# A change to a kernel

A Trainium2 kernel in raw Bass. Each change is traced through the code before it is run; then its result is given, and at the end why.

## The inputs

From the reference program:

~~~python
kernel_name = 'mk_gps_d4_gnn_r16_3df359'
~~~

The reference program's inputs, by name, type and shape:

~~~text
x: float32 [512, 768]
src: int32 [16384]
dst: int32 [16384]
L0_gnn_W1: float32 [768, 6144]
L0_gnn_a_src1: float32 [8, 768]
L0_gnn_a_dst1: float32 [8, 768]
L0_gnn_b1: float32 [6144]
L0_gnn_W2: float32 [6144, 768]
L0_gnn_a_src2: float32 [1, 768]
L0_gnn_a_dst2: float32 [1, 768]
L0_gnn_b2: float32 [768]
L0_mix_ln1_g: float32 [768]
L0_mix_ln1_b: float32 [768]
L0_mix_qkv_w: float32 [768, 2304]
L0_mix_qkv_b: float32 [2304]
L0_mix_w_orf: float32 [12, 64, 384]
L0_mix_proj_w: float32 [768, 768]
L0_mix_proj_b: float32 [768]
L0_mix_ln2_g: float32 [768]
L0_mix_ln2_b: float32 [768]
L0_mix_fc1_w: float32 [768, 3072]
L0_mix_fc1_b: float32 [3072]
L0_mix_fc2_w: float32 [3072, 768]
L0_mix_fc2_b: float32 [768]
L0_ffn_input_ids: int32 [1, 128]
L0_ffn_gate_w: float32 [768, 8]
L0_ffn_gate_bias: float32 [8]
L0_ffn_w1: float32 [8, 768, 192]
L0_ffn_w2: float32 [8, 192, 768]
L0_ffn_w3: float32 [8, 768, 192]
L0_ffn_w1s: float32 [768, 192]
L0_ffn_w2s: float32 [192, 768]
L0_ffn_w3s: float32 [768, 192]
L1_gnn_W1: float32 [768, 768]
L1_gnn_a_src1: float32 [8, 96]
L1_gnn_a_dst1: float32 [8, 96]
L1_gnn_b1: float32 [768]
L1_gnn_W2: float32 [768, 768]
L1_gnn_a_src2: float32 [1, 768]
L1_gnn_a_dst2: float32 [1, 768]
L1_gnn_b2: float32 [768]
L1_mix_ln_gamma: float32 [768]
L1_mix_ln_beta: float32 [768]
L1_mix_w_qkv: float32 [2304, 768]
L1_mix_w_proj: float32 [768, 768]
L1_mix_b_proj: float32 [768]
L1_ffn_fc1_w: float32 [192, 768]
L1_ffn_fc1_b: float32 [192]
L1_ffn_fc2_w: float32 [768, 192]
L1_ffn_fc2_b: float32 [768]
L1_ffn_gate_pair: float32 [6, 2, 768]
L1_ffn_atom_in_w: float32 [5, 192, 768]
L1_ffn_atom_in_b: float32 [5, 192]
L1_ffn_atom_out_w: float32 [5, 768, 192]
L1_ffn_atom_out_b: float32 [5, 768]
L1_ffn_balance_bias: float32 [6, 2]
L2_gnn_W: float32 [768, 768]
L2_gnn_b: float32 [768]
L2_mix_Wq: float32 [768, 768]
L2_mix_bq: float32 [768]
L2_mix_Wk: float32 [768, 768]
L2_mix_bk: float32 [768]
L2_mix_Wv: float32 [768, 768]
L2_mix_bv: float32 [768]
L2_mix_Wo: float32 [768, 768]
L2_mix_bo: float32 [768]
L2_ffn_shared_gate: float32 [768, 1536]
L2_ffn_shared_up: float32 [768, 1536]
L2_ffn_shared_down: float32 [1536, 768]
L2_ffn_routed_gate: float32 [3, 768, 1536]
L2_ffn_routed_up: float32 [3, 768, 1536]
L2_ffn_routed_down: float32 [3, 1536, 768]
L2_ffn_router_w: float32 [768, 3]
L2_ffn_routing_bias: float32 [3]
L3_gnn_W: float32 [768, 768]
L3_gnn_b: float32 [768]
L3_mix_qkv_w: float32 [768, 2304]
L3_mix_qkv_b: float32 [2304]
L3_mix_proj_w: float32 [768, 768]
L3_mix_proj_b: float32 [768]
L3_mix_fc1_w: float32 [768, 3072]
L3_mix_fc1_b: float32 [3072]
L3_mix_fc2_w: float32 [3072, 768]
L3_mix_fc2_b: float32 [768]
L3_mix_ln1_w: float32 [768]
L3_mix_ln1_b: float32 [768]
L3_mix_ln2_w: float32 [768]
L3_mix_ln2_b: float32 [768]
L3_ffn_router_w: float32 [768, 8]
L3_ffn_w1: float32 [8, 768, 192]
L3_ffn_b1: float32 [8, 192]
L3_ffn_w2: float32 [8, 192, 768]
L3_ffn_b2: float32 [8, 768]
~~~

## The kernel

This version passes the check below. Parts that the changes do not touch are left out, as marked.

~~~python
from contextlib import ExitStack, contextmanager
import concourse.bass as bass
import numpy as np
from concourse import mybir
F32 = mybir.dt.float32
F32R = mybir.dt.float32r
BF16 = mybir.dt.bfloat16
I32 = mybir.dt.int32
I16 = mybir.dt.int16
ALU = mybir.AluOpType
ACT = mybir.ActivationFunctionType
AX_X = mybir.AxisListType.X
P = 128
N = 512
D = 768
KC = D // P
NT = N // P
# ... lines 18 to 22 left out
GAT = 8
# ... lines 24 to 39 left out
COL = {}
# ... lines 41 to 49 left out
class Side:
# ... lines 51 to 53 left out
    def due(self, sem, k=1):
        n = self.seen[sem.name] = self.seen.get(sem.name, 0) + k
        return n if self.i is None else self.i * self.per.get(sem.name, 0) + n
    def coming(self, sem):
        n = self.seen.get(sem.name, 0) + 1
        return n if self.i is None else self.i * self.per.get(sem.name, 0) + n
    def step(self, ins):
        ins.then_inc(self.own, 1)
        self.eng.wait_ge(self.own, self.due(self.own))
    @contextmanager
    def loop(self, what, n):
        key = f"{what}/{self.name}"
        self.per = self.events.get(key, {})
        before, held = dict(self.seen), dict(self.pending)
# ... lines 68 to 120 left out
def build(nc, t, out, only=None, LOOP_EVENTS={}):
# ... lines 122 to 129 left out
    ctx = ExitStack()
    with ctx:
        def sb(name, shape, dt=F32, where=ctx):
            return where.enter_context(nc.sbuf_tensor(name, shape, dt))
        def sem(name):
            return ctx.enter_context(nc.semaphore(name))
        raw = sb("raw", [P, 2, 3, KC, P])
        w_hi = sb("w_hi", [P, 2, 3, KC, P], F32R)
        w_lo = sb("w_lo", [P, 2, 3, KC, P], F32R)
# ... lines 139 to 144 stand in the diff
        exp_02, head_f, exp_1 = ((sb(f"{n}_0", [P, KC, N]), sb(f"{n}_1", [P, KC, N])) for n in ("exp_02", "head_f", "exp_1"))
        with ExitStack() as s:
            x_n = sb("x_n", [P, NT, D], F32R, s)
        w1_ring = sb("w1_ring", [P, 4, D])
        u_all = sb("u_all", [P, KC, 2 * GAT])
        u_hi = sb("u_hi", [P, KC, 2 * GAT], F32R)
        u_lo = sb("u_lo", [P, KC, 2 * GAT], F32R)
        ident_r = sb("ident_r", [P, P], F32R)
        row = sb("row", [P, N])
        rows = sb("rows", [P, 2, D])
# ... lines 155 to 159 left out
        counts = sb("counts", [P, NT, N], I16)
        no_edge = sb("no_edge", [P, NT, N], BF16)
        junk = sb("junk", [1, 16])
        ident = sb("ident", [P, P])
        ones = sb("ones", [P, P])
# ... lines 165 to 167 left out
        al = sb("al", [P, 2, NT, GAT])
        gat_v = sb("gat_v", [P, 4, NT, GAT])
        gat_r = sb("gat_r", [P, 2, NT, 8])
        gat_inv = sb("gat_inv", [P, 2, NT])
        with ExitStack() as s:
            e_hi = sb("e_hi", [P, NT, N], F32R, s)
            e_lo = sb("e_lo", [P, NT, N], F32R, s)
        with ExitStack() as s:
            edge_w = [sb(f"edge_w{u}", [P, NT, N], F32, s) for u in range(2)]
# ... lines 177 to 191 left out
        with ExitStack() as s:
            k_n = sb("k_n", [P, 2, NT, P], F32, s)
            v_n = sb("v_n", [P, 2, NT, P + 2], F32, s)
            q_t = sb("q_t", [P, 2, N], F32, s)
# ... lines 196 to 198 left out
        with ExitStack() as s:
            gate_s = sb("gate_s", [P, 12, NT, 8], F32, s)
            comb_n = sb("comb_n", [P, NT, 16], F32, s)
            with ExitStack() as s2:
                comb_t = sb("comb_t", [16, N], F32, s2)
                sel = sb("sel", [16, 3 * D], F32, s2)
                sel_now = sb("sel_now", [16, D], F32, s2)
            with ExitStack() as s2:
# ... lines 207 to 211 left out
        ps = ctx.enter_context(nc.psum_tensor("ps", [P, 8, N], F32))
        scr_n = scr[:, :, :].rearrange("p k n -> p (k n)").rearrange("p (m d) -> p m d", m=NT)
        hidden = exp_1[0]
# ... lines 215 to 231 stand in the diff
            n = W1_EARLY + slot + slot // 4
            return [m for m in ((n, n + 1) if slot % 4 == 3 else (n,)) if m < GAT * KC]
        def v_at(group, m):
            u = 4 * group + m
            v = w1_ring[:, :, :].rearrange("p a d -> p (a d)")[:, u * 396:u * 396 + 396] if u < 7 else scr[:, 2, 0:396]
            return v.rearrange("p (h c) -> p h c", h=6)
        head_n = [v[:, :, :].rearrange("p k n -> p (k n)")[:, 0:2 * GAT * C2].rearrange(
            "p (m h c) -> p m h c", m=2, h=GAT) for v in head_f]
        loaded, edges_in, rows_in, sel_in = (sem(n) for n in ("loaded", "edges_in", "rows_in", "sel_in"))
        orf_in = [sem(f"orf_in{b}") for b in range(2)]
        k2_made, q2_made = sem("k2_made"), sem("q2_made")
        setup_done = sem("setup_done")
        hot_made, hot_used = sem("hot_made"), sem("hot_used")
        pool_done = sem("pool_done")
        raw_in = [sem(f"raw_in{b}") for b in range(6)]
        w_high, w_split, w_used = sem("w_high"), sem("w_split"), sem("w_used")
        raw_used = sem("raw_used")
        tile_for = {"act": sem("tile_for_act"), "dve": sem("tile_for_dve")}
        bank_free = {r: [sem(f"bank_free_by_{r}{b}") for b in range(8)] for r in ("act", "dve")}
        act_to_dve, act_to_pe = sem("act_to_dve"), sem("act_to_pe")
        dve_to_act, dve_to_pe = sem("dve_to_act"), sem("dve_to_pe")
        rows_free, orf_free = sem("rows_free"), sem("orf_free")
        act_own, dve_own = sem("act_own"), sem("dve_own")
# ... lines 255 to 260 stand in the diff
        logits_out, row_terms, row_sets = sem("logits_out"), sem("row_terms"), sem("row_sets")
        exps_merged, inv_made = sem("exps_merged"), sem("inv_made")
# ... lines 263 to 265 left out
        def _(sp):
# ... lines 267 to 272 left out
            for n, (first, count, whole, before) in enumerate(stretches):
# ... lines 274 to 277 left out
                freed, freed_turns = raw_used if whole else w_split, before + count
                with sp.Fori(1, count) as i:
                    for b in range(6):
                        sp.wait_ge(freed, i * 6 + (before * 6 + b - 5))
                        load(i + first, b)
        @block.gpsimd
        def _(pool):
# ... lines 285 to 288 left out
            pool.iota(iota[:, :], pattern=[[1, N]], base=0, channel_multiplier=0).then_inc(setup_done, 1)
            pool.memset(ones[:, :], 1.0).then_inc(setup_done, 1)
# ... lines 291 to 309 left out
        def _(pe):
# ... lines 311 to 316 left out
            def done(mm, b, reader):
                mm.then_inc(tile_for[reader], 1)
                S.pending[b] = reader
# ... lines 320 to 426 left out
            def norm(since=None):
# ... lines 428 to 437 left out
                for j in range(KC):
                    pe.wait_ge(act_to_pe, S.due(act_to_pe))
# ... lines 440 to 448 left out
            def first_norm(e):
# ... lines 450 to 457 left out
                if e % 2 == 0 and 0 <= j < KC:
                    if j == 0:
                        use(7)
                    pe.wait_ge(act_to_pe, S.due(act_to_pe))
# ... lines 462 to 503 left out
            def x_to_nodes(units):
                for u in units:
                    half, w = divmod(u, KC)
# ... lines 507 to 709 left out
            def experts(X, what, n, per_chunk):
                def expert(first):
                    turn_t(X, "act", normed, last=False)
                    if first:
                        combine_rows()
                    pe.wait_ge(dve_to_pe, S.due(dve_to_pe))
                    if not per_chunk:
                        use(6)
                        done(pe.matmul(ps[:, 6], sel_now[:, 0:P], comb_t[:, :], start=True, stop=True), 6, "dve")
                    for g in range(2):
                        for j in range(3):
                            blocks()
                            f = 3 * g + j
                            tile_t(f, g, j, X, "dve")
                            if per_chunk:
                                use(6)
                                done(pe.matmul(ps[:, 6], sel_now[:, f * P:f * P + P], comb_t[:, :], start=True, stop=True),
                                     6, "dve")
                            blocks_used(1, False)
                    turn_t(H, "dve", chunks_due())
                expert(True)
                with S.loop(what, n - 1):
                    expert(False)
# ... lines 733 to 770 left out
            def gat_logits():
                pe.wait_ge(u_split, S.due(u_split))
                use(6)
                for k in range(KC):
                    pe.wait_ge(dve_to_pe, plain[k])
                    mm = mm3(ps[0:2 * GAT, 6], u_hi[:, k], u_lo[:, k], A[0][:, k], A[1][:, k], k == 0, k == KC - 1)
# ... lines 777 to 782 left out
            def gat_source(h):
# ... lines 784 to 787 left out
                done(pe.matmul(ps[:, b], gat_sel[0:16, h], row[0:16, :], start=True, stop=True), b, "dve")
            def gat_targets(half, b):
                pe.wait_ge(row_terms, half + 1)
                use(b)
                for m in range(NT):
                    mm = pe.transpose(ps[0:8, b, m * P:m * P + P], gat_r[:, half, m], ident[:, :])
                done(mm, b, "dve")
            def gat_head_rows(h):
                pe.wait_ge(row_sets, h // 4 + 1)
                for r in range(2):
                    b = (6 if h % 2 else 2) + r
                    use(b)
                    if owed[0]:
# ... lines 801 to 813 stand in the diff
                            mm = mm3(ps[:, b, 0:384].rearrange("p (j c) -> p j c", j=3), A[0][:, k, c], A[1][:, k, c],
                                     w_hi[:, g, :, k], w_lo[:, g, :, k], k == 0, k == KC - 1)
# ... lines 816 to 818 left out
            def gat_product(h):
                b = h % 2
                use(b)
                for k in range(NT):
                    pe.wait_ge(dve_to_pe, S.due(dve_to_pe))
                for m in range(NT):
                    for k in range(NT):
                        mm = pe.matmul(ps[:, b, m * P:m * P + C2], e_one[h % 4](k)[:, m * P:m * P + P],
                                       head_n[k // 2][:, k % 2, h], start=k == 0, stop=k == NT - 1, skip_group_check=True)
                done(mm, b, "dve")
                S.pending[b] = "act"
# ... lines 830 to 897 left out
            if part("mix1"):
                since = linear_attention(B, "attention1")
                gat_logits()
                def beside_projection(f, half=False):
                    if (f, half) == (4, True):
                        gat_source(4)
                        gat_source(5)
                    if (f, half) == (5, True):
                        gat_targets(0, 1)
                    if (f, half) == (5, False):
                        gat_source(6)
                        gat_source(7)
                        gat_head_rows(0)
# ... lines 911 to 917 left out
                        gat_source(3)
                turn_t(H, "dve", since, last=False, behind_chunk=behind_chunk, after=beside_projection,
# ... lines 920 to 935 stand in the diff
                acc_n = acc[:, :, :].rearrange("p k n -> p (k n)").rearrange("p (m d) -> p m d", m=NT)
                transposes(lambda m, j: acc_n[:, m, j * P:j * P + P], "act")
# ... lines 938 to 942 left out
            if part("ffn1"):
# ... lines 944 to 950 left out
                def class_gates():
                    pe.wait_ge(dve_to_pe, S.due(dve_to_pe))
                    for k in range(KC):
                        mm = pe.matmul(ps[:, 6, 0:30], ones[:, :], aux[:, k % 4, (k // 4) * 32:(k // 4) * 32 + 30],
# ... lines 955 to 984 left out
                for f in range(KC):
                    use(f)
                    for k in range(2):
                        if f == 0:
                            pe.wait_ge(act_to_pe, S.due(act_to_pe))
# ... lines 990 to 1039 left out
            if part("ffn3"):
# ... lines 1041 to 1060 left out
                for n in range(3):
                    for f in range(KC):
                        q = 6 * n + f
                        whole_block(turn + n, f)
                        if q < 16:
                            use(f)
                            c = slice(64 * (q // 2), 64 * (q // 2) + 64)
                            for k in range(KC):
                                if q == 0:
                                    pe.wait_ge(act_to_pe, S.due(act_to_pe))
# ... lines 1071 to 1076 left out
                for n in range(3):
                    if n == 0:
                        pe.wait_ge(act_to_pe, S.due(act_to_pe))
# ... lines 1080 to 1098 left out
                pe.wait_ge(act_to_pe, S.due(act_to_pe))
# ... lines 1100 to 1103 left out
        def _(act):
# ... lines 1105 to 1107 left out
            def freed(ins, b):
                ins.then_inc(bank_free["act"][b], 1)
                act.wait_ge(bank_free["act"][b], S.due(bank_free["act"][b]))
            def mark(sem):
                marks[0] = (marks[0] + 1) % 7
                act.activation(junk[:, marks[0]:marks[0] + 1], ones[0:1, 0:1], ACT.Copy).then_inc(sem, 1)
# ... lines 1114 to 1126 left out
            def norm(src, dst, X, beta=None):
                for j in range(KC):
# ... lines 1129 to 1131 left out
                    act.activation(aux[:, j % 4], scr[:, j], ACT.Square).then_inc(act_to_pe, 1)
                act.wait_ge(dve_to_act, S.due(dve_to_act))
                act.activation(row[:, :], row[:, :], ACT.Sqrt).then_inc(act_to_dve, 1)
                if X:
                    for j in range(KC):
                        act.wait_ge(dve_to_act, S.due(dve_to_act))
                        bias = {"bias": col(beta, j)} if beta else {}
                        act.activation(X[0][:, j], dst[:, j], ACT.Identity, **bias).then_inc(act_to_dve, 1)
            def norm_twice(beta):
                for j in range(KC):
# ... lines 1142 to 1144 left out
                    act.activation(aux[:, j % 4], scr[:, j], ACT.Square).then_inc(act_to_pe, 1)
# ... lines 1146 to 1149 left out
                for j in range(KC):
                    act.wait_ge(dve_to_act, S.due(dve_to_act))
                    act.activation(B[0][:, j], acc[:, j], ACT.Identity, bias=col(beta, j)).then_inc(act_to_dve, 1)
# ... lines 1153 to 1165 left out
            def edge_weights():
                act.wait_ge(tile_for["act"], S.due(tile_for["act"], 2))
                for m in range(NT):
# ... lines 1169 to 1172 left out
                    e2 = act.activation(aux[:, q + 1], ps[:, 3], ACT.Exp, bias=nv[:, 3, m:m + 1])
                    if m < NT - 1:
                        e2.then_inc(act_to_dve, 1)
                    else:
                        freed(e2, 3)
# ... lines 1178 to 1180 left out
            def head_output(bias, from_psum=False):
                for s in range(KC + 1):
                    if s < KC:
# ... lines 1184 to 1190 left out
                        act.activation(aux[:, q], src, ACT.Exp, bias=bias(s))
                        r = act.activation(aux[:, q + 1], src, ACT.Relu, bias=bias(s))
# ... lines 1193 to 1197 left out
                    if s >= 1:
                        act.wait_ge(dve_to_act, S.due(dve_to_act))
                        act.activation(H[0][:, s - 1], scr[:, s - 1], ACT.Identity, bias=-1.0).then_inc(act_to_dve, 1)
# ... lines 1201 to 1207 stand in the diff
            def next_w1(used):
                for n in used:
                    if n + W1_RING < GAT * KC:
                        act.wait_ge(w1_free, n + 2)
                        load_w1(n + W1_RING)
                    if n % KC == KC - 1 and n // KC + 2 < GAT:
                        act.wait_ge(w1_free, n + 2)
                        load_u_rows(n // KC + 2)
            def first_w1():
                act.wait_ge(w1_free, 1)
# ... lines 1218 to 1224 left out
            def gelu_turn(i, slots=True):
                for j in range(KC):
                    if j == 3 and not slots:
                        act.wait_ge(w1_free, GAT * KC + 1)
                        act.copy(u_hi[:, :, :], u_all[:, :, :]).then_inc(u_high, 1)
                    act.wait_ge(tile_for["act"], S.due(tile_for["act"]))
                    S.step(act.activation(ps[:, j], ps[:, j], ACT.Gelu_apprx_tanh, bias=col("L0_mix_fc1_b", i * KC + j)))
# ... lines 1232 to 1234 left out
                if slots:
                    for j in range(KC):
# ... lines 1237 to 1255 stand in the diff
                freed(e2, b + 1)
                act.wait_ge(bank_free["act"][b], S.due(bank_free["act"][b]))
                mark(act_to_dve)
            def gat_scaled(h):
                accn = acc[:, :, :].rearrange("p k n -> p (k n)").rearrange("p (m d) -> p m d", m=NT)
                act.wait_ge(inv_made, h + 1)
                for m in range(NT):
                    ins = act.activation(accn[:, m, h * C1:h * C1 + C1], ps[:, h % 2, m * P:m * P + C1], ACT.Identity,
                                         scale=gat_inv[:, h % 2, m:m + 1])
                freed(ins, h % 2)
# ... lines 1266 to 1268 left out
            def head_weights(h):
                act.wait_ge(tile_for["act"], S.due(tile_for["act"], 2))
                for m in range(NT):
                    q = 2 * (m % 2)
                    e1 = act.activation(aux[:, q], ps[:, 6], ACT.Exp, bias=al[:, 0, m, h:h + 1])
                    if m == NT - 1:
                        freed(e1, 6)
                    e2 = act.activation(aux[:, q + 1], ps[:, 7], ACT.Exp, bias=nv[:, 3, m:m + 1])
                    if m < NT - 1:
                        e2.then_inc(exps_made, 1)
# ... lines 1279 to 1287 left out
            def head_elu(h):
                for s in range(KC + 1):
                    if s < KC:
# ... lines 1291 to 1293 left out
                        act.activation(ps[:, s], ps[:, s], ACT.Relu, bias=b).then_inc(act_to_dve, 1)
                    if s >= 1:
                        act.wait_ge(dve_to_act, S.due(dve_to_act))
                        act.activation(H[0][:, s - 1], ps[:, s - 1], ACT.Identity, bias=-1.0).then_inc(act_to_dve, 1)
            def x_nodes():
                for u in range(2 * KC):
                    half, w = divmod(u, KC)
# ... lines 1301 to 1359 left out
            def experts(what, n):
                with S.loop(what, n) as i:
                    gated_high(KC)
# ... lines 1363 to 1368 left out
            def router_exp():
                act.wait_ge(dve_to_act, S.due(dve_to_act))
                act.activation(gate_s[:, 1], gate_s[:, 0], ACT.Exp).then_inc(act_to_dve, 1)
# ... lines 1372 to 1383 left out
            if "mix0" in parts:
# ... lines 1385 to 1397 left out
                for h in range(GAT):
                    head_elu(h)
                    if h + 1 < GAT:
                        aggregate_high()
                    if h + 2 < GAT:
# ... lines 1403 to 1409 left out
            if "ffn0" in parts:
                load_rows(ROW_L1)
# ... lines 1412 to 1417 stand in the diff
                S.step(act.activation(gate_s[:, 4], gate_s[:, 3], ACT.Ln))
                mark(act_to_dve)
# ... lines 1420 to 1428 stand in the diff
                gated_high(2)
            norm_twice("L1_mix_ln_beta")
            if "mix1" in parts:
                load_rows(ROW_KV1)
# ... lines 1433 to 1448 stand in the diff
                load_rows(ROW_L1B)
                act.wait_ge(dve_to_act, S.due(dve_to_act))
                features_n()
                edge_weights()
            if "ffn1" in parts:
# ... lines 1454 to 1461 left out
                act.activation(rt[:, 3, 0:6], rt[:, 2, 0:6], ACT.Exp).then_inc(act_to_dve, 1)
                act.activation(junk[:, 7:8], ones[0:1, 0:1], ACT.Gelu)
                for q in range(2):
                    act.wait_ge(tile_for["act"], S.due(tile_for["act"]))
                    freed(act.activation(scr[:, q], ps[:, q], ACT.Gelu, bias=col("L1_ffn_in_b", q)), q)
                    mark(act_to_pe)
# ... lines 1468 to 1480 left out
            if "ffn2" in parts:
                norm(x, acc, A)
                act.wait_ge(dve_to_act, S.due(dve_to_act))
                act.activation(gate_s[:, 2, :, 0:3], gate_s[:, 1, :, 0:3], ACT.Exp, scale=-1.0).then_inc(act_to_dve, 1)
# ... lines 1485 to 1496 left out
            if "ffn3" in parts:
# ... lines 1498 to 1507 left out
                act.activation(gate_s[:, 2], gate_s[:, 1], ACT.Exp).then_inc(act_to_dve, 1)
# ... lines 1509 to 1513 left out
                for q in range(16):
                    act.wait_ge(tile_for["act"], S.due(tile_for["act"]))
                    c, c0 = slice(q % 8 * 64, q % 8 * 64 + 64), 64 * (q // 2)
                    freed(act.activation(hidden[:, q // 8, c], ps[:, q % 6, c0:c0 + 64], ACT.Gelu_apprx_tanh,
                                         bias=col("L3_ffn_b1", q)), q % 6)
# ... lines 1519 to 1535 left out
        def _(dve):
# ... lines 1537 to 1540 left out
            def freed(ins, b):
                ins.then_inc(bank_free["dve"][b], 1)
                dve.wait_ge(bank_free["dve"][b], S.due(bank_free["dve"][b]))
            def mark(sem):
                marks[0] = (marks[0] + 1) % 7
                dve.memset(junk[:, 8 + marks[0]:9 + marks[0]], 0.0).then_inc(sem, 1)
# ... lines 1547 to 1549 left out
            def low(X, j, v, beta=None):
                dve.wait_ge(act_to_dve, S.due(act_to_dve))
                if beta:
                    dve.scalar_tensor_tensor(out=X[1][:, j], in0=v, scalar=col(beta, j), in1=X[0][:, j], op0=ALU.add,
                                             op1=ALU.subtract).then_inc(dve_to_pe, 1)
                    return
                dve.tensor_tensor(X[1][:, j], v, X[0][:, j], ALU.subtract).then_inc(dve_to_pe, 1)
# ... lines 1557 to 1676 left out
            def diagonals(v, block):
                dve.tensor_tensor(aux[:, :, block * P:block * P + P], ident[:, :].unsqueeze(1).to_broadcast([P, NT, P]),
                                  v.unsqueeze(2).to_broadcast([P, NT, P]), ALU.mult).then_inc(dve_to_pe, 1)
# ... lines 1680 to 1696 left out
            def edge_weights():
                def low_e(m):
                    dve.tensor_tensor(e_lo[:, m], scr[:, m], e_hi[:, m], ALU.subtract).then_inc(dve_to_pe, 1)
# ... lines 1700 to 1715 left out
            def head_output(from_psum=False):
                for s in range(KC + 2):
# ... lines 1718 to 1727 left out
                    if s >= 2:
                        j = s - 2
                        dve.wait_ge(act_to_dve, S.due(act_to_dve))
                        dve.scalar_tensor_tensor(out=H[1][:, j], in0=scr[:, j], scalar=-1.0, in1=H[0][:, j], op0=ALU.add,
                                                 op1=ALU.subtract).then_inc(dve_to_pe, 1)
            def attention_vectors(blocks):
                for n in blocks:
# ... lines 1735 to 1737 left out
                    dve.wait_ge(w1_in[n % W1_RING], (n // W1_RING + 1) * 16)
# ... lines 1739 to 1743 left out
                    ins.then_inc(w1_free, 1)
                    dve.wait_ge(w1_free, n + 2)
            def head_diag(v, block):
                dve.tensor_tensor(diag[:, :, block * P:block * P + P], ident[:, :].unsqueeze(1).to_broadcast([P, NT, P]),
                                  v.unsqueeze(2).to_broadcast([P, NT, P]), ALU.mult).then_inc(diag_made, 1)
# ... lines 1749 to 1766 left out
            def head_low(m):
                if m != NT - 2:
                    dve.wait_ge(exps_made, S.due(exps_made))
                dve.tensor_tensor(e_lo[:, m], scr[:, m], e_hi[:, m], ALU.subtract).then_inc(e_split, 1)
# ... lines 1771 to 1854 left out
            def performer():
# ... lines 1856 to 1885 left out
                def out_low(c):
                    dve.wait_ge(act_to_dve, S.due(act_to_dve))
                    dve.tensor_tensor(H[1][:, c], aux[:, 3], H[0][:, c], ALU.subtract).then_inc(dve_to_pe, 1)
# ... lines 1889 to 1918 left out
            def linear_attention(what, eps):
# ... lines 1920 to 1925 left out
                with S.loop(what, 3) as i:
# ... lines 1927 to 1958 left out
                    for g in range(2):
                        dve.wait_ge(act_to_dve, S.due(act_to_dve))
                        f = bass.ds(2 * i + g, 1)
                        dve.tensor_tensor(H[1][:, f].rearrange("p o n -> p (o n)"), aux[:, 2 + g],
                                          H[0][:, f].rearrange("p o n -> p (o n)"), ALU.subtract).then_inc(dve_to_pe, 1)
# ... lines 1964 to 1973 left out
            def experts(what, n, limit, per_chunk, beside=None):
                def expert(i):
                    dve.tensor_copy(sel_now[:, :], sel[:, bass.ds(i * D, D)]).then_inc(dve_to_pe, 1) if per_chunk else \
                        dve.tensor_copy(sel_now[:, 0:P], sel[:, bass.ds(i * P, P)]).then_inc(dve_to_pe, 1)
                    if not per_chunk:
                        dve.wait_ge(tile_for["dve"], S.due(tile_for["dve"]))
                        freed(dve.tensor_copy(row[:, :], ps[:, 6]), 6)
                    if beside:
                        beside(2 * i)
                    for j in range(KC):
                        if per_chunk:
                            clamped(j, j, limit)
                        else:
                            dve.wait_ge(tile_for["dve"], S.due(tile_for["dve"]))
                            freed(dve.tensor_tensor(scr[:, j], scr[:, j], ps[:, j], ALU.mult), j)
                            dve.tensor_tensor(scr[:, j], scr[:, j], row[:, :], ALU.mult).then_inc(dve_to_act, 1)
                        if j >= 1:
                            low(H, j - 1, scr[:, j - 1])
                    low(H, KC - 1, scr[:, KC - 1])
                    if beside:
                        beside(2 * i + 1)
                    add_t(x)
                if beside:
                    for i in range(n):
                        expert(i)
                else:
                    with S.loop(what, n) as i:
                        expert(i)
            def gat_vectors(blocks):
# ... lines 2003 to 2012 stand in the diff
                            S.step(ins)
                    ins.then_inc(w1_free, 1)
                    dve.wait_ge(w1_free, GAT_W1 + 2 + k)
                if KC - 1 in blocks:
                    mark(rows_free)
            most, total, top, src_02 = (gat_v[:, n] for n in range(4))
# ... lines 2019 to 2034 left out
            def gat_terms(half):
                c = slice(4 * half, 4 * half + 4)
# ... lines 2037 to 2039 left out
                dve.tensor_tensor(gat_r[:, half, :, 0:4], al[:, 1, :, c], top[:, :, c], ALU.subtract)
                S.step(dve.scalar_tensor_tensor(out=gat_r[:, half, :, 4:8], in0=al[:, 1, :, c], scalar=0.2, in1=top[:, :, c],
                                                op0=ALU.mult, op1=ALU.subtract))
# ... lines 2043 to 2056 stand in the diff
                        dve.wait_ge(exps_merged, S.due(exps_merged))
                        dve.scalar_tensor_tensor(out=e, in0=e, scalar=1.0, in1=counts[:, m - 1], op0=ALU.min, op1=ALU.mult)\
                           .then_inc(dve_to_pe, 1)
            def gat_inverse(h):
                inv = gat_inv[:, h % 2]
                dve.wait_ge(tile_for["dve"], S.due(tile_for["dve"]))
                S.step(dve.tensor_scalar(inv, ps[:, h % 2, :].rearrange("p (m c) -> p m c", m=NT)[:, :, C1], 1e-16, None, ALU.add))
                dve.reciprocal(inv, inv).then_inc(inv_made, 1)
# ... lines 2065 to 2071 left out
            def best(src, eq, mask):
                S.step(dve.tensor_reduce(nv[:, 8], src, AX_X, ALU.max))
                S.step(dve.tensor_tensor(eq, src, nv[:, 8, :].unsqueeze(2).to_broadcast(list(src.shape)), ALU.is_equal))
                S.step(dve.scalar_tensor_tensor(out=eq, in0=eq, scalar=-100.0, in1=gate_s[:, 11, :, 0:src.shape[2]],
                                                op0=ALU.mult, op1=ALU.add))
                S.step(dve.tensor_reduce(nv[:, 8], eq, AX_X, ALU.min))
                S.step(dve.tensor_tensor(mask, eq,
                                         nv[:, 8, :].unsqueeze(2).to_broadcast(list(src.shape)), ALU.is_equal))
            def numbers():
                for e in range(8):
                    dve.memset(gate_s[:, 11, :, e:e + 1], float(e))
# ... lines 2083 to 2086 left out
            def router_logits(n):
                dve.wait_ge(tile_for["dve"], S.due(tile_for["dve"]))
                freed(dve.tensor_copy(row[0:n, :], ps[0:n, 6]), 6)
# ... lines 2090 to 2096 stand in the diff
                best(rank, tmp, mask)
                S.step(dve.tensor_tensor(two, two, mask, ALU.add))
                S.step(dve.tensor_tensor(two, two, score, ALU.mult))
                S.step(dve.tensor_reduce(nv[:, 9], two, AX_X, ALU.add))
                S.step(dve.tensor_scalar(nv[:, 9], nv[:, 9], 1e-6 if n == 8 else 0.0, None, ALU.max))
# ... lines 2102 to 2107 stand in the diff
            dve.wait_ge(edges_in, 32)
            dve.wait_ge(setup_done, n_setup)
# ... lines 2110 to 2126 left out
            if "mix0" in parts:
# ... lines 2128 to 2145 left out
                dve.tensor_tensor(u_lo[:, :, :], u_all[:, :, :], u_hi[:, :, :], ALU.subtract).then_inc(u_split, 1)
# ... lines 2147 to 2166 left out
                for h in range(GAT):
# ... lines 2168 to 2174 left out
                    for u in range(2 * NT):
# ... lines 2176 to 2180 left out
                        if h + 1 == GAT and u >= NT:
# ... lines 2182 to 2185 left out
                for m in range(NT):
                    dve.wait_ge(act_to_dve, S.due(act_to_dve))
                    dve.tensor_tensor(bn[1][:, m], accn[:, m], bn[0][:, m], ALU.subtract)
# ... lines 2189 to 2191 left out
            if "ffn0" in parts:
# ... lines 2193 to 2195 left out
                S.step(dve.tensor_scalar(gate_s[:, 1], gate_s[:, 0], -1.0, None, ALU.mult))
                dve.tensor_tensor(gate_s[:, 1], gate_s[:, 1], gate_s[:, 0], ALU.max).then_inc(dve_to_act, 1)
                dve.wait_ge(act_to_dve, S.due(act_to_dve))
                dve.tensor_scalar(gate_s[:, 3], gate_s[:, 2], 1.0, None, ALU.add).then_inc(dve_to_act, 1)
                dve.wait_ge(act_to_dve, S.due(act_to_dve))
                dve.scalar_tensor_tensor(out=gate_s[:, 5], in0=gate_s[:, 0], scalar=0.0, in1=gate_s[:, 4], op0=ALU.max,
                                         op1=ALU.add).then_inc(dve_to_act, 1)
                dve.wait_ge(act_to_dve, S.due(act_to_dve))
# ... lines 2204 to 2211 stand in the diff
                S.step(dve.tensor_tensor(gat_sel[0:16], ones[0:16, :].unsqueeze(1).to_broadcast([16, GAT, P]),
                                         ident[0:16, 0:GAT].unsqueeze(2).to_broadcast([16, GAT, P]), ALU.mult))
                for j in range(2):
                    clamped(j, j, 10.0)
                for j in range(2):
                    low(H, j, scr[:, j])
# ... lines 2218 to 2237 left out
            if "gnn1" in parts:
                gat_maxima(6)
                gat_maxima(7)
                gat_terms(1)
# ... lines 2242 to 2250 stand in the diff
                features_n(lambda m: terms(sn, m))
                source_row()
# ... lines 2253 to 2258 left out
            if "ffn1" in parts:
                norm(x, acc, None, 1e-5)
                g3 = small[:, :, GP:GP + 12]
                for k in range(KC):
                    o = aux[:, k % 4, (k // 4) * 32:(k // 4) * 32 + 30]
                    xk = acc[:, k, 0:NCLS]
                    dve.tensor_tensor(o[:, 0:12].rearrange("p (n r) -> p n r", r=2), g3[:, k].rearrange("p (n r) -> p n r", r=2),
                                      xk.unsqueeze(2).to_broadcast([P, NCLS, 2]), ALU.mult)
# ... lines 2267 to 2301 left out
                bias = COL["L1_ffn_in_b"] + 2
# ... lines 2303 to 2411 left out
def weight_stream(v, parts):
# ... lines 2413 to 2438 left out
    if "gnn0" in parts:
        w1, w2 = v["L0_gnn_W1"], v["L0_gnn_W2"]
# ... lines 2441 to 2509 left out
def lay_out(v, parts):
# ... lines 2511 to 2517 left out
    rows = np.zeros((NROWS, 2, D), np.float32)
    rows[0:8, 0], rows[0:8, 1] = v["L0_gnn_a_src1"], v["L0_gnn_a_dst1"]
    rows[ROW_L0B, 0], rows[ROW_L0B, 1] = v["L0_gnn_a_src2"][0], v["L0_gnn_a_dst2"][0]
    rows[ROW_L1, 0], rows[ROW_L1, 1] = v["L1_gnn_a_src1"].reshape(D), v["L1_gnn_a_dst1"].reshape(D)
    rows[ROW_L1B, 0], rows[ROW_L1B, 1] = v["L1_gnn_a_src2"][0], v["L1_gnn_a_dst2"][0]
    rows[ROW_KV0] = v["L0_mix_qkv_b"].reshape(3, D)[1:]
    rows[ROW_KV2, 0], rows[ROW_KV2, 1] = v["L2_mix_bk"], v["L2_mix_bv"]
    rows[ROW_KV3] = v["L3_mix_qkv_b"].reshape(3, D)[1:]
# ... lines 2526 to 2560 left out
~~~

## The check

Each version is built for the chip and then run in the instruction-level simulator with its race detector on. The run must end, and the outputs must be finite and agree with the reference within bounds. A version can fail by a data race, a semaphore race, a deadlock, NaN or inf, wrong values, a read of memory that it has not written, or a refusal by the build. The simulator fills memory that was never written with NaN and refuses most reads of bytes that still belong to an earlier tile.

## Change 1, to the kernel above

~~~diff
--- before.py
+++ after.py
@@ -139,6 +139,8 @@
         x = sb("x", [P, KC, N])
         acc = sb("acc", [P, KC, N])
         scr = sb("scr", [P, KC, N])
+        with ExitStack() as s:
+            aux_r = sb("aux_r", [P, 4, N], F32R, s)
         aux = sb("aux", [P, 4, N])
         with ExitStack() as s:
             A, B, H = ((sb(f"{n}_hi", [P, KC, N], F32R, s), sb(f"{n}_lo", [P, KC, N], F32R, s)) for n in "ABH")
@@ -215,17 +217,18 @@
         counts_f = exp_02[0]
         spread = w1_ring[:, :, :].rearrange("p a d -> p (a d)")[:, 0:NT * N].rearrange("p (m n) -> p m n", m=NT)
         elu_exp = exp_02[1]
+        gat_set = aux_r[0:8, :, :]
         gat_sel = w1_ring[:, :, :].rearrange("p a d -> p (a d)")[:, NT * N:NT * N + GAT * P].rearrange("p (h c) -> p h c", h=GAT)
         e_one = [lambda m: edge_w[0][:, m], lambda m: exp_1[0][:, m], lambda m: exp_1[1][:, m], lambda m: spread[:, m]]
-        e_slope = [lambda m: edge_w[1][:, m], lambda m: exp_1[m // 2][:, 4 + m % 2], lambda m: exp_02[0][:, m],
-                   lambda m: exp_02[1][:, m]]
-        slope_of = [0, 1, 0, 1, 2, 3, 0, 1]
+        e_slope = [lambda m: edge_w[1][:, m], lambda m: exp_1[m // 2][:, 4 + m % 2]]
         GAT_W1 = GAT * KC
         x_n_lo = A[0][:, :, :].rearrange("p k n -> p (k n)").rearrange("p (m d) -> p m d", m=NT)
         diag = scr[:, 4:6].rearrange("p a n -> p (a n)").rearrange("p (m c) -> p m c", m=NT)
         def w1_slot(n):
             return w1_ring[:, n] if n < 4 else w1_last[:, :]
         W1_RING, W1_EARLY = 5, 4
+        def gat_w1(k):
+            return w1_ring[:, k] if k < 4 else head_f[k - 4][:, :, :].rearrange("p k n -> p (k n)")[:, 0:D]
         def w1_loads(slot):
             return len([n for n in range(GAT_W1) if n % W1_RING == slot])
         def w1_blocks_at(slot):
@@ -255,6 +258,7 @@
         stored = sem("stored")
         w1_in = [sem(f"w1_in{b}") for b in range(W1_RING)]
         u_rows_in = [sem(f"u_rows_in{b}") for b in range(2)]
+        gat_w1_in = [sem(f"gat_w1_in{b}") for b in range(2)]
         w1_free, u_high, u_split = sem("w1_free"), sem("u_high"), sem("u_split")
         nodes_made, diag_made = sem("nodes_made"), sem("diag_made")
         exps_made, e_raw, e_split = sem("exps_made"), sem("e_raw"), sem("e_split")
@@ -801,13 +805,14 @@
                         pe.matmul(ps[0:2, b, 0:2], ones_b[:, :], ones_b[:, :], start=True, stop=True,
                                   skip_group_check=True).then_inc(w_used, owed[0])
                         owed[0] = 0
-                    done(pe.matmul(ps[:, b], gat_sel[0:8, 4 * r + h % 4], aux[0:8, 2 + h // 4], start=True, stop=True), b, "act")
+                    pe.matmul(ps[:, b], ident_r[0:8, 4 * r + h % 4:4 * r + h % 4 + 1].to_broadcast([8, P]), gat_set[:, 2 + h // 4], start=True, stop=False)
+                    done(pe.matmul(ps[:, b], ident_r[0:8, 4 * r + h % 4:4 * r + h % 4 + 1].to_broadcast([8, P]), gat_set[:, h // 4], start=False, stop=True), b, "act")
             def gat_features(between):
                 for g in range(2):
                     blocks(3)
                     for m in range(NT):
                         t = 4 * g + m
-                        b = (0, 1, 4, 5)[t % 4]
+                        b = (0, 1, 4, 5, 4, 5, 4, 5)[t]
                         use(b)
                         c = slice(m * P, m * P + P)
                         for k in range(KC):
@@ -920,16 +925,21 @@
                        halfway=lambda f: beside_projection(f, True))
             if part("gnn1"):
                 def beside_features(t):
-                    if t == 1:
+                    if t == 0:
                         gat_targets(1, 4)
-                    if t in (1, 2):
-                        gat_head_rows(t)
+                    if t in (0, 1, 3):
+                        gat_head_rows((1, 2, None, 3)[t])
+                    if t == 5:
+                        pe.wait_ge(act_to_pe, S.due(act_to_pe))
+                    if t in (5, 6):
+                        gat_product(t - 5)
+                        gat_head_rows(t - 1)
                 gat_features(beside_features)
-                gat_head_rows(3)
-                pe.wait_ge(act_to_pe, S.due(act_to_pe))
-                for h in range(GAT):
+                for h in range(2, GAT):
+                    if h == 4:
+                        pe.wait_ge(act_to_pe, S.due(act_to_pe))
                     gat_product(h)
-                    if h + 4 < GAT:
+                    if h < 4:
                         gat_head_rows(h + 4)
                 unpend()
                 pe.wait_ge(act_to_pe, S.due(act_to_pe))
@@ -1201,7 +1211,8 @@
             def load_w1(n):
                 act.dma_start(w1_slot(n % W1_RING), t["w1"][n]).then_inc(w1_in[n % W1_RING], 16)
             def load_gat_w1(k):
-                act.dma_start(w1_ring[:, k % 4], t["w1"][GAT_W1 + k]).then_inc(w1_in[k % 4], 16)
+                act.dma_start(gat_w1(k), t["w1"][GAT_W1 + k])\
+                   .then_inc(w1_in[k] if k < 4 else gat_w1_in[k - 4], 16)
             def load_u_rows(h):
                 act.dma_start(u_rows[:, h % 2], t["rows"][bass.ds(h, 1)].rearrange("o a d -> (o a) d").partition_broadcast(P))\
                    .then_inc(u_rows_in[h % 2], 16)
@@ -1237,19 +1248,18 @@
                         next_w1(used_at(12 * i + KC + j - 1))
             def gat_feature(u):
                 g, m = divmod(u, NT)
-                b = (0, 1, 4, 5)[u % 4]
+                b = (0, 1, 4, 5, 4, 5, 4, 5)[u]
                 act.wait_ge(tile_for["act"], S.due(tile_for["act"]))
                 freed(act.copy(head_n[m // 2][:, m % 2, 4 * g:4 * g + 4, 0:C1],
                                ps[:, b, 0:384].rearrange("p (h c) -> p h c", h=4)), b)
             def gat_exps(h):
                 b = 6 if h % 2 else 2
-                before = [u for u in range(h) if slope_of[u] == slope_of[h]]
-                if before:
-                    act.wait_ge(exps_merged, NT * (before[-1] + 1))
+                if h >= 2:
+                    act.wait_ge(exps_merged, NT * (h - 1))
                 act.wait_ge(tile_for["act"], S.due(tile_for["act"], 2))
                 for m in range(NT):
                     e1 = act.activation(e_one[h % 4](m), ps[:, b], ACT.Exp, bias=al[:, 0, m, h:h + 1])
-                    e2 = act.activation(e_slope[slope_of[h]](m), ps[:, b + 1], ACT.Exp, bias=gat_v[:, 3, m, h:h + 1])
+                    e2 = act.activation(e_slope[h % 2](m), ps[:, b + 1], ACT.Exp, bias=gat_v[:, 3, m, h:h + 1])
                     if m < NT - 1:
                         e2.then_inc(act_to_dve, 1)
                 e1.then_inc(bank_free["act"][b], 1)
@@ -1412,6 +1422,8 @@
                 for k in range(4):
                     load_gat_w1(k)
                 norm(x, acc, A)
+                for k in range(4, KC):
+                    load_gat_w1(k)
                 act.wait_ge(dve_to_act, S.due(dve_to_act))
                 act.activation(gate_s[:, 2], gate_s[:, 1], ACT.Exp, scale=-1.0).then_inc(act_to_dve, 1)
                 act.wait_ge(dve_to_act, S.due(dve_to_act))
@@ -1420,9 +1432,6 @@
                 act.wait_ge(dve_to_act, S.due(dve_to_act))
                 act.activation(gate_s[:, 6], gate_s[:, 5], ACT.Sqrt).then_inc(act_to_dve, 1)
                 act.dma_start(sel[0:16, :], t["sel0"]).then_inc(sel_in, 16)
-                for k in range(4, KC):
-                    act.wait_ge(w1_free, GAT_W1 + k - 2)
-                    load_gat_w1(k)
                 experts("experts0", 2)
                 act.wait_ge(w1_free, GAT_W1 + 1 + KC)
                 act.copy(u_hi[:, :, :], u_all[:, :, :]).then_inc(u_high, 1)
@@ -1433,16 +1442,26 @@
                 linear_attention("attention1", "zero")
             if "gnn1" in parts:
                 gat_exps(0)
-                for u in range(2 * NT):
-                    gat_feature(u)
-                    if u in (1, 2):
-                        gat_exps(u)
+                gat_feature(0)
+                gat_exps(1)
+                gat_feature(1)
+                gat_exps(2)
+                gat_feature(2)
+                gat_feature(3)
                 mark(act_to_pe)
                 gat_exps(3)
-                for h in range(4, GAT):
-                    gat_exps(h)
-                    gat_scaled(h - 4)
-                for h in range(GAT - 4, GAT):
+                gat_feature(4)
+                gat_feature(5)
+                gat_exps(4)
+                gat_feature(6)
+                gat_scaled(0)
+                gat_exps(5)
+                gat_feature(7)
+                mark(act_to_pe)
+                for h in range(1, 3):
+                    gat_scaled(h)
+                    gat_exps(h + 5)
+                for h in range(3, GAT):
                     gat_scaled(h)
                 mark(act_to_pe)
                 head_output(lambda j: col("L1_gnn_b1", j), True)
@@ -2003,10 +2022,10 @@
                 for k in blocks:
                     if k == 0:
                         dve.wait_ge(rows_in, S.due(rows_in, 16))
-                    dve.wait_ge(w1_in[k % 4], (w1_loads(k % 4) + k // 4 + 1) * 16)
+                    dve.wait_ge(w1_in[k] if k < 4 else gat_w1_in[k - 4], (w1_loads(k) + 1) * 16 if k < 4 else 16)
                     for r in range(2):
                         product = flat[:, r * D:r * D + D]
-                        S.step(dve.tensor_tensor(product, w1_ring[:, k % 4], rows[:, r], ALU.mult))
+                        S.step(dve.tensor_tensor(product, gat_w1(k), rows[:, r], ALU.mult))
                         ins = dve.tensor_reduce(u_all[:, k, r * GAT:r * GAT + GAT], product.rearrange("p (h c) -> p h c", h=GAT),
                                                 AX_X, ALU.add)
                         if r == 0:
@@ -2043,14 +2062,15 @@
                 mark(row_terms)
             def gat_targets(half, b):
                 dve.wait_ge(tile_for["dve"], S.due(tile_for["dve"]))
-                freed(dve.tensor_copy(aux[0:8, 2 + half], ps[0:8, b]), b)
+                S.step(dve.tensor_copy(gat_set[:, 2 + half], ps[0:8, b]))
+                freed(dve.tensor_tensor(gat_set[:, half], ps[0:8, b], gat_set[:, 2 + half], ALU.subtract), b)
                 mark(row_sets)
             def gat_weights(h):
                 for m in range(NT + 1):
                     if m < NT:
                         e = e_one[h % 4](m)
                         dve.wait_ge(act_to_dve, S.due(act_to_dve))
-                        dve.scalar_tensor_tensor(out=e, in0=e, scalar=1.0, in1=e_slope[slope_of[h]](m), op0=ALU.min, op1=ALU.max)\
+                        dve.scalar_tensor_tensor(out=e, in0=e, scalar=1.0, in1=e_slope[h % 2](m), op0=ALU.min, op1=ALU.max)\
                            .then_inc(exps_merged, 1)
                     if m >= 1:
                         e = e_one[h % 4](m - 1)
@@ -2090,7 +2110,7 @@
                 mark(dve_to_pe)
                 dve.wait_ge(tile_for["dve"], S.due(tile_for["dve"]))
                 freed(dve.tensor_copy(gate_s[:, 0, :, 0:n], ps[:, 7, 0:32].rearrange("p (m e) -> p m e", m=NT)[:, :, 0:n]), 7)
-            def combine(n, score, rank):
+            def combine(n, score, rank, beside=None):
                 mask, two, tmp = gate_s[:, 7, :, 0:n], gate_s[:, 8, :, 0:n], gate_s[:, 9, :, 0:n]
                 best(rank, tmp, two)
                 S.step(dve.scalar_tensor_tensor(out=rank, in0=two, scalar=-3e38, in1=rank, op0=ALU.mult, op1=ALU.add))
@@ -2102,6 +2122,8 @@
                 S.step(dve.reciprocal(nv[:, 9], nv[:, 9]))
                 dve.tensor_tensor(comb_n[:, :, 0:n], two, nv[:, 9, :].unsqueeze(2).to_broadcast([P, NT, n]), ALU.mult)\
                    .then_inc(dve_to_pe, 1)
+                if beside:
+                    beside()
                 dve.wait_ge(tile_for["dve"], S.due(tile_for["dve"]))
                 freed(dve.tensor_copy(comb_t[:, :], ps[0:16, 6]), 6)
                 dve.wait_ge(sel_in, S.due(sel_in, 16))
@@ -2204,8 +2226,8 @@
                 for m in range(NT):
                     ins = dve.tensor_tensor(gate_s[:, 10, m], gate_s[:, 6, m], vecs[:, V_GATE:V_GATE + 8], ALU.add)
                 S.step(ins)
-                combine(8, gate_s[:, 6], gate_s[:, 10])
-                experts("experts0", 2, 10.0, True, lambda n: gat_vectors((range(4), range(4, KC))[n]) if n < 2 else None)
+                combine(8, gate_s[:, 6], gate_s[:, 10], lambda: gat_vectors(range(3)))
+                experts("experts0", 2, 10.0, True, lambda n: gat_vectors(range(3, KC)) if n == 1 else None)
                 dve.tensor_copy(sel_now[:, 0:2 * P], sel[:, 2 * D:2 * D + 2 * P]).then_inc(dve_to_pe, 1)
                 dve.wait_ge(u_high, S.due(u_high))
                 dve.tensor_tensor(u_lo[:, :, :], u_all[:, :, :], u_hi[:, :, :], ALU.subtract).then_inc(u_split, 1)
@@ -2242,9 +2264,9 @@
                 gat_targets(1, 4)
                 for h in range(GAT):
                     gat_weights(h)
-                    if h >= 2:
-                        gat_inverse(h - 2)
-                for h in range(GAT - 2, GAT):
+                    if h >= 3:
+                        gat_inverse(h - 3)
+                for h in range(GAT - 3, GAT):
                     gat_inverse(h)
                 head_output(True)
                 mark(dve_to_act)
~~~

### Trace

1. Hunks in order.
- New `aux_r` [P,4,N] F32R in a closed `ExitStack`, just before `aux`.
- `gat_set = aux_r[0:8]`; `e_slope` cut to two entries; `gat_w1(k)` puts k=4,5 in `head_f[0]`, `head_f[1]`.
- New semaphores `gat_w1_in0/1`.
- PE `gat_head_rows`: two accumulating F32R matmuls, stationary `ident_r` column broadcast to [8,P], moving `gat_set`; feature banks (0,1,4,5,4,5,4,5).
- PE gnn1: targets at t=0, head rows at t=0,1,3,5,6, products 0,1 at t=5,6, two `act_to_pe` waits.
- ACT `load_gat_w1`, `gat_feature` banks, `gat_exps` wait `NT*(h-1)`.
- ACT ffn0: loads 4,5 moved after `norm`, their `w1_free` waits removed.
- ACT gnn1: new order, two marks before the scaled tail.
- DVE `gat_vectors` waits and source; `gat_targets` writes high and low into `gat_set`; `gat_weights` uses `h % 2`.
- DVE `combine(beside)`, vectors 0..2 there, 3..5 at n==1; inverse lag 3.

2. Space and aliasing. `aux_r` is freed at once, and `aux` has the same 8192 bytes per partition, so both names cover one range and the total does not grow. `gat_set` is written as `aux_r` (DVE copy into 2+half, subtract into half) and read as `aux_r`, behind `row_sets` (`h // 4 + 1`). Head rows 0..3 read slots 2 and 0, heads 4..7 slots 3 and 1; each is written under that name first. New: `aux[0:8, 0:2]` is overwritten too. `gat_vectors` (`flat`) ends in ffn0. The DVE position of `gat_targets(0, 1)` is left out. The return to `aux` is ACT `head_output`, after `gat_scaled(7)`, behind product 7, behind head rows 7 in matmul order: closed by `inv_made` 8.

3. Operand legality. Both matmul operands are F32R on partitions 0..7, K=8, output one full bank. DVE writing F32R matches `e_lo`. One PSUM input in the subtract. The stationary operand has a step of 0 along the free dimension; the Trainium skill does not say whether that is accepted. The writer of `ident_r` is left out. Values: the broadcast column 4r+h%4 selects that row as `gat_sel[0:8, 4r+h%4]` did; high plus low restores the fp32 value. Copy then subtract is ordered by `S.step`.

4. Weight loads. k=0..3 wait `(w1_loads(k)+1)*16`, the old formula with k//4=0. k=4,5 wait 16 on fresh semaphores, one DMA each. Are `head_f` bytes free when the DMA lands? They are issued after ACT `norm(x, acc, A)`, whose last waits on `dve_to_act` follow all earlier DVE work on layer 0. Other users of `head_f` are left out. Reuse: `gat_feature` writes `head_n` in gnn1, after `act.wait_ge(w1_free, GAT_W1 + 1 + KC)` = 55, reached at k=5 (48+2+5). `w1_free` still climbs 50..55 in k order. `beside()` in `combine` waits only on `rows_in`, DMAs that ACT issued earlier and DVE's own instructions (`S.step`, `w1_free`), so no cycle forms.

5. `tile_for["act"]` order. PE: H0(2), F0, H1(2), F1, H2(2), F2, F3, H3(2), F4, F5, [P0] H4, F6, [P1] H5, F7, P2, H6, P3, H7. This takes `between(t)` as called after tile t; that line is left out. ACT: E0, F0, E1, F1, E2, F2, F3, mark, E3, F4, F5, E4, F6, S0, E5, F7, mark, S1, E6, S2, E7, S3..S7. The sequences match, 16+8 counts. Banks agree on both sides.

6. `act_to_pe`. First mark after F3 (heads 0..3 for all m), waited at t=5 before P0. Second after F7, waited at h=4 before P4, the first reader of group 1. Third after S7, waited after `unpend()`. Each mark follows `freed`, which waits for the copy or, for the third mark, for the activation in `gat_scaled`. Can ACT pass the second mark before PE's first wait? F7 needs PE past t=5, so no; the third needs product 7, past h=4.

7. `tile_for["dve"]` order. PE: T1 (t=0, bank 4), P0..P7. DVE: T1, then inverses 0..7. Could P0 raise the count before DVE's T1 wait? P0 waits on `dve_to_pe` from W0, which DVE runs after T1. Bank 4: T1 at t=0, F2 uses it through `use(4)`, freed by DVE. T1 needs `row_terms` 2 from `gat_terms(1)`, after maxima 6 and 7, whose sources PE issued in mix1.

8. Progress by hand. DVE: T1, W0, W1, W2, W3, I0, W4, I1, W5, I2, W6, I3, W7, I4..I7. E2 waits merged 4 (W0), E3 merged 8 (W1). P0 needs W0 and bank 0 (F0 freed). H4 needs bank 2 freed by E2 and `row_sets` 2. E4 waits merged 12 (W2). F6 follows on both. S0 needs I0, after W3 (needs E3, done) and P0. P1 needs W1 and bank 1 (F1). H5 needs E3. E5 waits merged 16. P2 needs bank 0 from S0 and W2. S1 needs I1, after W4 (E4) and P1. H6 needs E4; E6 waits merged 20 (W4). P3 needs S1. H7 needs E5. S2 needs I2, after W5 (E5). E7 waits merged 24 (W5). S3 needs I3 after W6 (E6); P4 needs S2 and W4; I4 follows W7 (E7); P5 needs S3; P6 needs S4; P7 needs S5. Nothing cycles.

9. `e_slope` reuse. E(h) overwrites `e_slope[h%2]`, last read by W(h-2), whose four merges end at 4(h-2)+4 = 4(h-1). The wait matches exactly. `e_slope[1]` uses `exp_1` slots 4,5, disjoint from `e_one` slots 0..3.

10. `e_one` reuse. E(h) overwrites `e_one[h%4]`, read by P(h-4). H(h) follows P(h-4) on PE: P0 H4, P1 H5, P2 H6, P3 H7. The Trainium skill (TensorE: Matmul & The Clock Gate) states matmuls end in program order, so the `tile_for["act"]` wait covers it. `spread` in `w1_ring` is first written at E3, long after the weights were consumed.

11. `gat_inv[:, h%2]` reuse. I2 overwrites slot 0, read by S0. I2 waits P2, which waits `bank_free["act"][0]` from S0's last activation. Same for each later h. Bank h%2: I(h) reads before S(h) through `inv_made`, and P(h+2) writes after S(h).

12. `dve_to_pe` with a longer DVE lead. W1..W3 can raise the count before P0's waits; these are monotone increments from one engine, and the earlier version also let W0..W2 run ahead of P0. Product h waits counts 4h+1..4h+4 past the base, met only by W(h). `act_to_dve` remains four per head.

13. Weighing. Counts, banks and buffer reuse close on printed lines. Open points rest on unseen matter: acceptance of the zero-step F32R stationary operand by the build, then the `aux`/`aux_r` overlap in slots 0,1 during late mix1, then `head_f` as DMA target. The riskiest traced access is E4 overwriting `e_one[0]` after P0, closed by `act.wait_ge(tile_for["act"], S.due(tile_for["act"], 2))` behind H4. The forecast is a pass, with a build refusal as the likeliest alternative.

Verdict before the run: it passes the check (chance of passing: 62 in 100).

### Result

The version passed the check. It also gave the right result on a Trainium2 chip.

## Why change 1 passed

A near version read memory that it had not written, or went out of bounds:

~~~text
RuntimeError: Attempt to read data for sbuf tensor w1_ring (id: 28) accessed memory that's potentially conflicting with
  - ring_r (line 133, 
~~~

From that version to this one:

~~~diff
--- before.py
+++ after.py
@@ -148,6 +148,4 @@
         with ExitStack() as s:
             x_n = sb("x_n", [P, NT, D], F32R, s)
-        with ExitStack() as s:
-            ring_r = sb("ring_r", [P, 4, D], F32R, s)
         w1_ring = sb("w1_ring", [P, 4, D])
         u_all = sb("u_all", [P, KC, 2 * GAT])
@@ -220,5 +218,4 @@
         spread = w1_ring[:, :, :].rearrange("p a d -> p (a d)")[:, 0:NT * N].rearrange("p (m n) -> p m n", m=NT)
         elu_exp = exp_02[1]
-        gat_sel_r = ring_r[:, :, :].rearrange("p a d -> p (a d)")[:, NT * N:NT * N + GAT * P].rearrange("p (h c) -> p h c", h=GAT)
         gat_set = aux_r[0:8, :, :]
         gat_sel = w1_ring[:, :, :].rearrange("p a d -> p (a d)")[:, NT * N:NT * N + GAT * P].rearrange("p (h c) -> p h c", h=GAT)
@@ -809,6 +806,6 @@
                                   skip_group_check=True).then_inc(w_used, owed[0])
                         owed[0] = 0
-                    pe.matmul(ps[:, b], gat_sel_r[0:8, 4 * r + h % 4], gat_set[:, 2 + h // 4], start=True, stop=False)
-                    done(pe.matmul(ps[:, b], gat_sel_r[0:8, 4 * r + h % 4], gat_set[:, h // 4], start=False, stop=True), b, "act")
+                    pe.matmul(ps[:, b], ident_r[0:8, 4 * r + h % 4:4 * r + h % 4 + 1].to_broadcast([8, P]), gat_set[:, 2 + h // 4], start=True, stop=False)
+                    done(pe.matmul(ps[:, b], ident_r[0:8, 4 * r + h % 4:4 * r + h % 4 + 1].to_broadcast([8, P]), gat_set[:, h // 4], start=False, stop=True), b, "act")
             def gat_features(between):
                 for g in range(2):
@@ -2235,5 +2232,5 @@
                 dve.wait_ge(u_high, S.due(u_high))
                 dve.tensor_tensor(u_lo[:, :, :], u_all[:, :, :], u_hi[:, :, :], ALU.subtract).then_inc(u_split, 1)
-                S.step(dve.tensor_tensor(gat_sel_r[0:16], ones[0:16, :].unsqueeze(1).to_broadcast([16, GAT, P]),
+                S.step(dve.tensor_tensor(gat_sel[0:16], ones[0:16, :].unsqueeze(1).to_broadcast([16, GAT, P]),
                                          ident[0:16, 0:GAT].unsqueeze(2).to_broadcast([16, GAT, P]), ALU.mult))
                 for j in range(2):
~~~

The weak point was a second name over live SBUF bytes. In both versions the matmuls in `gat_head_rows` pair the F32R `gat_set` with an F32R selector.

The near version laid `ring_r` over `w1_ring` and made DVE write the selector as `gat_sel_r[0:16]`, elements 2048 to 3071 of each partition's 3072. `gat_source` still reads `gat_sel[0:16, h]`, a view of `w1_ring`. Those bytes then belonged to `ring_r`, which fits the message: a read of `w1_ring` "potentially conflicting with" `ring_r`. The printed part of the message names no instruction; `gat_source` is the likely reader, since it reads `gat_sel` after that write.

The rule comes from the message and the check's description: most reads of bytes that belong to another tensor are refused.

That read also stands in the passing kernel. It is protected by `dve.tensor_tensor(gat_sel[0:16], ...)`, which writes under the name that is read. The head rows take their selector from `ident_r[0:8, ...].to_broadcast([8, P])`, so `ring_r` is not needed.

The remaining new alias, `aux_r` over `aux`, obeys the rule. `gat_targets` writes `gat_set[:, 2 + half]` and `gat_set[:, half]`, and PE reads them as `gat_set` after `pe.wait_ge(row_sets, h // 4 + 1)`. The near version on a chip: not run.

The trace in hindsight. Step 2 decided the aliasing risk by checking that `gat_set` is written and read as `aux_r`; steps 5 to 11 closed the reordered schedule, and the counts 55 and 4 to 24 recount correctly. The trace named `gat_sel` only for its values, in step 3; it did not examine who writes those bytes or the reader `gat_source`, where the near version likely broke.

Left-out lines carried step 2 (`flat`, the DVE place of `gat_targets(0, 1)`), step 3 (the writer of `ident_r`), step 4 (other users of `head_f`) and step 5 (when `between(t)` is called).

The result settles step 13's doubts for this kernel: the build took the zero-step stationary operand, the check accepted the `aux_r` overlap and the `head_f` loads, and the chip run was right.

To carry over. When a change lays a tensor of another dtype over an existing SBUF tensor, list every reader of those bytes, unchanged ones included. Check that each reads under the name that last wrote them.
